# A change to a kernel

A Trainium2 kernel in raw Bass. Each change is traced through the code before it is run; then its result is given, and at the end why.

## The inputs

From the reference program:

~~~python
kernel_name = 'mk_conv_attn_hybrid_d2_conv_nchw512_r2_86bd14'
~~~

The reference program's inputs, by name, type and shape:

~~~text
x: float32 [4, 256, 32, 32]
L0_conv_norm_gamma: float32 [256]
L0_conv_norm_beta: float32 [256]
L0_conv_wq: float32 [256, 256]
L0_conv_bq: float32 [256]
L0_conv_wk: float32 [256, 256]
L0_conv_bk: float32 [256]
L0_conv_wv: float32 [256, 256]
L0_conv_bv: float32 [256]
L0_conv_wp: float32 [256, 256]
L0_conv_bp: float32 [256]
L1_attn_q_w: float32 [256, 256]
L1_attn_k_w: float32 [256, 256]
L1_attn_v_w: float32 [256, 256]
L1_attn_o_w: float32 [256, 256]
L1_attn_gate_w: float32 [512, 256]
L1_attn_up_w: float32 [512, 256]
L1_attn_down_w: float32 [256, 512]
L1_attn_norm1_w: float32 [256]
L1_attn_norm2_w: float32 [256]
L1_ffn_gate_w: float32 [8, 256]
L1_ffn_w1: float32 [8, 1024, 256]
L1_ffn_b1: float32 [8, 1024]
L1_ffn_w2: float32 [8, 256, 1024]
L1_ffn_b2: float32 [8, 256]
~~~

## The kernel

This version passes the check below. Parts that the changes do not touch are left out, as marked.

~~~python
from contextlib import ExitStack
import concourse.bass as bass
from concourse import mybir
F32 = mybir.dt.float32
F32R = mybir.dt.float32r
F16 = mybir.dt.float16
U32 = mybir.dt.uint32
ALU = mybir.AluOpType
ACT = mybir.ActivationFunctionType
AX = mybir.AxisListType
P = 128
B = 4
C = 256
T = 1024
CC = C // P
GROUP = 8
QB = T // P
GQ = 4
NG = QB // GQ
GN_EPS = 1e-6
LN_EPS = 1e-5
class Scope:
# ... lines 23 to 29 left out
    def sem(self, name):
        sem = self.ctx.enter_context(self.nc.semaphore(f"{self.tag}_{name}"))
# ... lines 32 to 62 left out
def prepare_weights(nc, tag, units, ident, fold, further=()):
    with ExitStack() as ctx:
# ... lines 65 to 70 left out
        through = s.ps("through", [P, CC])
# ... lines 72 to 78 left out
        strips = [(u, k) for u, (w, _, _) in enumerate(units) for k in range(w.shape[1] // P)]
# ... lines 80 to 82 left out
        with nc.Block() as block:
            @block.sync
            def _(sp):
                for u, (w, _, _) in enumerate(units):
# ... lines 87 to 91 left out
                for dst, src, sem in further:
                    sp.dma_start(dst, src, allow_slow_non_contiguous=dst.shape[-1] < P).then_inc(sem, 16)
            @block.tensor
            def _(pe):
                for n, (u, k) in enumerate(strips):
# ... lines 97 to 104 left out
                    if k == w.shape[1] // P - 1:
                        pe.wait_ge(turned_full, n + 1)
                        pe.sem_inc(unit_read, 1)
# ... lines 108 to 119 left out
            def _(act):
                for n, (u, k) in enumerate(strips):
# ... lines 122 to 132 left out
            def _(dve):
                for n, (u, k) in enumerate(strips):
# ... lines 135 to 150 left out
class GroupNorm:
    def __init__(self, s, tag, b0, b1, xs, loaded, gb, gb_loaded, group_mean, scale, shift):
        self.b0, self.bs, self.n = b0, slice(b0, b1), b1 - b0
# ... lines 154 to 159 left out
        self.pieces = [(b, c, h) for b in range(b0, b1) for c in range(CC) for h in range(2)]
    def statistics(self, dve, n):
        b, c, h = self.pieces[n]
# ... lines 163 to 165 left out
    def channel_moments(self, dve):
        dve.wait_ge(self.stats_done, len(self.pieces))
# ... lines 168 to 170 left out
        dve.wait_ge(self.stats_done, len(self.pieces) + self.n * CC)
# ... lines 172 to 187 left out
    def affine(self, dve):
# ... lines 189 to 192 left out
        gamma, beta = (self.gb[:, i, :].rearrange("p (b c) -> p b c", b=1).to_broadcast((P, self.n, CC)) for i in range(2))
# ... lines 194 to 198 left out
        dve.wait_ge(self.ready, 1)
def first_group_norm(nc, norm):
    with ExitStack() as ctx:
        s = Scope(nc, ctx, "gn")
        averages = s.ps("averages", [P, norm.n * CC * 2])
        with nc.Block() as block:
            @block.tensor
            def _(pe):
                norm.average(pe, averages[:, :])
            @block.scalar
            def _(act):
                norm.root(act)
            @block.vector
            def _(dve):
                for n in range(len(norm.pieces)):
                    norm.statistics(dve, n)
                norm.channel_moments(dve)
                norm.variance(dve, averages[:, :])
                norm.affine(dve)
def split_product(pe, out, pairs, start=True, stop=True):
    n = 3 * len(pairs)
    k = 0
    for ah, al, bh, bl in pairs:
        for a, b in ((ah, bh), (ah, bl), (al, bh)):
            last = pe.matmul(out, a, b, start=start and k == 0, stop=stop and k == n - 1)
            k += 1
    return last
# ... lines 226 to 232 stand in the diff
        self.raw = [s.sb(f"raw{i}", [P, PIECE]) for i in range(2)]
        self.hi, self.lo = ([s.sb(f"raw_{n}{i}", [P, PIECE], F16) for i in range(2)] for n in ("hi", "lo"))
        self.loaded, self.parts_stored = ([outer.sem(f"{n}{i}") for i in range(2)] for n in ("raw_loaded", "parts_stored"))
        self.scaled, self.hi_done, self.lo_done = (outer.sem(n) for n in ("raw_scaled", "raw_hi_done", "raw_lo_done"))
    def load(self, pool, n):
        pool.dma_start(self.raw[n % 2][:, :], self.splits[n][0]).then_inc(self.loaded[n % 2], 16)
    def run(self, pool, first, last, end):
        for n in range(first, last):
            q, (_, hi_to, lo_to) = n % 2, self.splits[n]
            pool.wait_ge(self.loaded[q], 16 * (n // 2 + 1))
            pool.tensor_scalar(self.raw[q][:, :], self.raw[q][:, :], GAIN, None, ALU.mult).then_inc(self.scaled, 1)
            pool.wait_ge(self.scaled, n + 1)
            if n >= 2:
                pool.wait_ge(self.parts_stored[q], 32 * (n // 2))
            pool.tensor_copy(self.hi[q][:, :], self.raw[q][:, :]).then_inc(self.hi_done, 1)
            pool.wait_ge(self.hi_done, n + 1)
            pool.tensor_tensor(self.lo[q][:, :], self.raw[q][:, :], self.hi[q][:, :], ALU.subtract).then_inc(self.lo_done, 1)
            pool.wait_ge(self.lo_done, n + 1)
            if n + 2 < end:
                self.load(pool, n + 2)
            pool.dma_start(hi_to, self.hi[q][:, :]).then_inc(self.parts_stored[q], 16)
            pool.dma_start(lo_to, self.lo[q][:, :]).then_inc(self.parts_stored[q], 16)
    def stored(self, pool, end):
        for q in range(2):
            pool.wait_ge(self.parts_stored[q], 16 * end)
def conv_attention(nc, xs, x1, scale, shift, norm, w, bias, bias_loaded, fold_bias, ident, token_weights, token_parts, pieces):
    SCALE = float(C) ** -0.5 / CW_GAIN ** 2
    UNITS, LAG = 12, 3
    SLOTS = 4
    STEPS = B * QB
    HALF = QB // 2
    with ExitStack() as ctx:
# ... lines 265 to 268 left out
        v_hi, v_lo = ([s.sb(f"v_{n}{i}", [P, QB, C], F16) for i in range(2)] for n in ("hi", "lo"))
        probs = [s.sb(f"probs{i}", [P, T]) for i in range(2)]
        ph_hi, ph_lo = ([s.sb(f"ph_{n}{i}", [P, T], F16) for i in range(SLOTS)] for n in ("hi", "lo"))
        pt_hi, pt_lo = ([s.sb(f"pt_{n}{i}", [P, QB, P], F16) for i in range(SLOTS)] for n in ("hi", "lo"))
# ... lines 273 to 276 left out
        rowmax, negmax = s.sb("rowmax", [P, QB]), s.sb("negmax", [P, QB])
        rowsum, scaled_sum, rowinv = s.sb("rowsum", [P, QB]), s.sb("scaled_sum", [P, QB]), s.sb("rowinv", [P, QB])
# ... lines 279 to 281 left out
        (bias_scaled, hn_act, hn_ready, unit_full, unit_hi, unit_done, score_full, max_done, neg_done, exp_done, sum_done, inv_done,
         ph_hi_done, ph_lo_done, x_biased, av_full, av_scaled, mixed_done, nat_hi_done, nat_lo_done) = (s.sem(n) for n in (
             "bias_scaled", "hn_act", "hn_ready", "unit_full", "unit_hi", "unit_done", "score_full", "max_done", "neg_done", "exp_done",
# ... lines 285 to 293 left out
        units = [(n, o, h) for n in ("q", "k") for o in range(CC) for h in range(2)] + [("v", n, 0) for n in range(QB // 2)]
# ... lines 295 to 301 left out
        def share(b, i):
            if b + 1 == B or (b == 0 and i < QB - 1):
                return range(0)
            return range(UNITS) if b == 0 else range(UNITS * i // QB, UNITS * (i + 1) // QB)
        with nc.Block() as block:
# ... lines 307 to 346 left out
            def _(pe):
                def unit(b, u):
                    name, o, h = units[u]
                    n = UNITS * b + u
                    if b < 2:
                        if n >= 4:
                            pe.wait_ge(unit_done, n - 3)
                        if b == 1 and u in (2, 3):
                            pe.wait_ge(mixed_done, QB - LAG - u % 2)
# ... lines 356 to 369 left out
                def scores(b, i):
                    if i == 0:
                        pe.wait_ge(unit_done, UNITS * b + QK)
                    if b * QB + i >= 2:
                        pe.wait_ge(exp_done, b * QB + i - 1)
# ... lines 375 to 380 left out
                def weighted(n):
                    b, i, q = n // QB, n % QB, n % SLOTS
# ... lines 383 to 389 left out
                    if n in (QB - LAG, QB - LAG + 1):
# ... lines 391 to 394 left out
                    split_product(pe, avx[n % 2][:, 0, :], [(pt_hi[q][:, j, :], pt_lo[q][:, j, :], v_hi[b % 2][:, j, :], v_lo[b % 2][:, j, :])
                                                            for j in range(QB)]).then_inc(av_full, 1)
# ... lines 397 to 399 left out
                for n in range(STEPS):
                    b, i = n // QB, n % QB
# ... lines 402 to 414 left out
            def _(act):
# ... lines 416 to 425 left out
                def high_part(b, u):
# ... lines 427 to 429 left out
                    if name == "v":
                        if o == 0 and b >= 2:
                            act.wait_ge(av_full, QB * (b - 1))
# ... lines 433 to 436 left out
                def exps(b, i):
                    n = b * QB + i
# ... lines 439 to 441 left out
                    act.activation(probs[i % 2][:, :], score[i % 2][:, :], ACT.Exp, bias=negmax[:, i:i + 1], scale=SCALE,
                                   accum_out=rowsum[:, i:i + 1]).then_inc(exp_done, 1)
                    act.wait_ge(exp_done, n + 1)
# ... lines 445 to 447 left out
                def mix(n):
                    i, g = n % QB, n // HALF
# ... lines 450 to 455 left out
                    act.wait_ge(nat_loaded[c % 2], 16 * (c // 2 + 1))
                    if c >= 2:
                        act.wait_ge(nat_turned[c % 2], 64 * (c // 2))
                    act.activation(nat_hi[c % 2][:, :], nat[c % 2][:, :], ACT.Copy, scale=W_GAIN).then_inc(nat_hi_done, 1)
                normalise(0)
                act.wait_ge(bias_scaled, 1)
                for u in range(UNITS):
                    high_part(0, u)
                for n in range(STEPS):
                    b, i = n // QB, n % QB
                    exps(b, i)
                    if n >= LAG:
                        mix(n - LAG)
                    if n == 4:
                        norm.root(act)
                    if n == 5:
                        act.wait_ge(norm.ready, 1)
                        normalise(1)
                    if n == 6:
                        normalise(2)
                    for u in share(b, i):
                        high_part(b + 1, u)
                    if n in SPLIT_AT:
                        weight_high(SPLIT_AT.index(n))
                    if n == QB + 2:
                        normalise(3)
                for n in range(STEPS - LAG, STEPS):
# ... lines 483 to 489 stand in the diff
                    for c in range(CC):
# ... lines 491 to 496 stand in the diff
                def normalise_lo(b):
                    for c in range(CC):
                        dve.wait_ge(hn_act, 2 * (b * CC + c) + 2)
                        dve.tensor_tensor(hn_lo[b % 2][:, c, :], hn[:, c, :], hn_hi[b % 2][:, c, :], ALU.subtract).then_inc(hn_ready, 1)
                def low_part(b, u):
                    name, o, h = units[u]
                    dve.wait_ge(unit_hi, UNITS * b + u + 1)
                    src = unit_bank(b, u)
                    if name == "v":
                        ts = slice(2 * o, 2 * o + 2)
                        dve.tensor_tensor(v_lo[b % 2][:, ts, :], src.rearrange("p (t d) -> p t d", t=2),
                                          v_hi[b % 2][:, ts, :], ALU.subtract).then_inc(unit_done, 1)
                    else:
                        hi, lo = (part[b % 2][:, o, h * 512:(h + 1) * 512] for part in dest[name])
                        dve.scalar_tensor_tensor(lo, src, qk_bias[:, bias_of[name], o:o + 1], hi, ALU.add, ALU.subtract).then_inc(unit_done, 1)
                def row_max(b, i):
                    n = b * QB + i
                    dve.wait_ge(score_full, n + 1)
                    if n >= 2:
                        dve.wait_ge(exp_done, n - 1)
                    dve.tensor_reduce(rowmax[:, i:i + 1], score[i % 2][:, :], AX.X, ALU.max).then_inc(max_done, 1)
                    dve.wait_ge(max_done, n + 1)
                    dve.tensor_scalar(negmax[:, i:i + 1], rowmax[:, i:i + 1], -SCALE, None, ALU.mult).then_inc(neg_done, 1)
                def weights_lo(n):
                    i = n % QB
                    dve.wait_ge(ph_hi_done, n + 1)
                    dve.scalar_tensor_tensor(ph_lo[n % SLOTS][:, :], probs[i % 2][:, :], P_GAIN, ph_hi[n % SLOTS][:, :],
                                             ALU.mult, ALU.subtract).then_inc(ph_lo_done, 1)
                def inverse(n):
                    i = n % QB
# ... lines 527 to 538 left out
                dve.wait_ge(bias_loaded, 64)
# ... lines 540 to 546 left out
                for n in range(STEPS):
                    b, i = n // QB, n % QB
# ... lines 549 to 564 left out
                    if n == QB + 3:
# ... lines 566 to 574 left out
D = C
H = 8
HD = D // H
# ... lines 578 to 588 left out
def token_block(nc, x1, t2, ident, ident_h, w, t1, mixed, norm1_w, norm2_w, pieces):
    SCALE = 2.0 / (float(HD) ** 0.5 * QK_GAIN ** 2)
    rounds = [(hg, qh) for qh in range(2) for hg in range(H // 4)]
    steps = [(r, kb) for r, (_, qh) in enumerate(rounds) for kb in range(4 * (qh + 1))]
# ... lines 593 to 598 left out
    with ExitStack() as ctx:
        s = Scope(nc, ctx, "block")
        u, h = s.sb("u", [P, NT, D]), s.sb("h", [P, NT, D])
        res = s.sb("res", [P, NT, D])
# ... lines 603 to 605 left out
        qk = s.sb("qk", [P, NT, 2, D])
        x2, h2 = qk[:, :, 0, :], qk[:, :, 1, :]
        v = s.sb("v", [P, NT, D])
# ... lines 609 to 612 left out
        n1, n2 = s.sb("n1", [P, D]), s.sb("n2", [P, D])
# ... lines 614 to 624 left out
        junk, junk_qk = s.sb("junk", [P, D]), s.sb("junk_qk", [P, D])
        squares = [probs[:, i, 2:4, :].rearrange("p a b -> p (a b)") for i in range(2)] + [turned_hi[:, :, :].rearrange("p c t -> p (c t)").bitcast(F32), turned_lo[:, :, :].rearrange("p c t -> p (c t)").bitcast(F32)]
        bank = s.ps("bank", [P, 8, 512])
        names = ("half_inv", "half_attn", "half_hi", "half_lo", "consts", "x_loaded0", "x_loaded1", "x_loaded2", "x_loaded3", "norm_loaded", "stats_done", "front_scal", "front_act", "late_scal", "late_act", "res_done", "u_done", "h_done",
                 "hsq_done", "h_full", "hT_hi", "hT_lo", "qkv_full", "qk_copied", "v_copied", "gsq_done", "fac_done",
                 "scaled", "squared", "summed", "stack_hi", "stack_dup", "stack_lo", "stack_x", "turned0", "turned1",
                 "score_full", "exp_done", "av_step", "inv_done", "attn_done", "aT_hi", "aT_lo",
                 "o_full", "x2_done", "x2sq_done", "h2_done", "h2_full", "h2T_hi", "h2T_lo", "gate_full", "silu_done", "ffprod_done",
                 "ff_hi_done", "ff_lo_done", "down_full", "o_added", "t2_done", "t2_stored", "log_done", "alpha_done", "passed")
        S = {n: s.sem(n) for n in names}
        FRONT_DVE, FRONT_ACT, LATE_DVE = 19, 6, 4
        def o_bank(pr):
            return 6 + pr if pr < 2 else 2 + pr
        def h_bank(b, pr):
            return ((5, 4, 5, 4) if isinstance(b, int) and b == 0 else (5, 5, 4, 4))[pr]
        def h2_bank(pr):
            return (4, 4, 5, 5)[pr]
        def attn_buf(r):
            return mixed[:, r % 2, :]
        with nc.Block() as block:
            @block.gpsimd
            def _(pool):
                pool.memset(ones[:, :], 1.0).then_inc(S["consts"], 1)
                pool.memset(later[:, :], 0.0).then_inc(S["consts"], 1)
                pool.memset(barrier[:, :], 0.0).then_inc(S["consts"], 1)
                for slot in range(2):
                    pool.memset(stack[:, slot, :, :, :, 3, :], 0.0).then_inc(S["consts"], 1)
                pool.wait_ge(S["consts"], 5)
                pool.affine_select(out=later[:, :], in_=later[:, :], compare_op=ALU.is_ge, fill=-BARRIER, base=0,
                                   pattern=[[1, P]], channel_multiplier=-1).then_inc(S["consts"], 1)
                pool.affine_select(out=barrier[:, :], in_=barrier[:, :], compare_op=ALU.not_equal, fill=BARRIER, base=0,
                                   pattern=[[-1, P]], channel_multiplier=1).then_inc(S["consts"], 1)
                for slot in range(2):
                    pool.memset(stack[:, slot, 0, :, :, 3, 2:4], 1.0).then_inc(S["consts"], 1)
                    pool.memset(stack[:, slot, 1, :, :, 3, 0:2], 1.0).then_inc(S["consts"], 1)
                def second_high(b):
                    for pr in range(PAIRS):
                        pool.wait_ge(S["stack_hi"], b * 3 * PAIRS + (3 * pr + 1))
                        pool.sem_inc(S["passed"], 1)
                        st = stack[:, pr % 2, 0, :, :, :, :]
# ... lines 665 to 671 stand in the diff
                pieces.stored(pool, len(pieces.splits))
            CONSTS = 11
            @block.sync
            def _(sp):
                def load(b, pr):
                    sp.wait_ge(S["res_done"], b * PAIRS)
                    sp.dma_start(t1[:, 2 * pr:2 * pr + 2, :], x1.rearrange("b (n t p) d -> b n p t d", p=P, t=2)[b, pr]).then_inc(S[f"x_loaded{pr}"], 16)
                def store(b, prs):
                    for pr in prs:
                        sp.wait_ge(S["t2_done"], b * PAIRS + (pr + 1))
                        sp.dma_start(t2.rearrange("(b n t p) d -> b n p t d", p=P, t=2, n=PAIRS)[b, pr],
                                     res[:, 2 * pr:2 * pr + 2, :]).then_inc(S["t2_stored"], 16)
                def turn(b, pr):
                    sp.wait_ge(S["stack_x"], b * PAIRS + (pr + 1))
                    sp.wait_ge(S["stack_dup"], b * PAIRS + (pr + 1))
                    if pr == 0 and (not isinstance(b, int) or b > 0):
                        sp.wait_ge(S["score_full"], b * 2 * NS)
                    sp.sem_inc(S["passed"], 1)
                    for t in (2 * pr, 2 * pr + 1):
                        for side in range(2):
                            sp.dma_start_transpose(qkT[:, side, :, t * P:(t + 1) * P],
                                                   stack[:, pr % 2, side, t % 2, :, :, :].rearrange("p h g d -> p (h g d)")).then_inc(S[f"turned{pr % 2}"], 16)
                for pr in range(PAIRS):
                    load(0, pr)
                for dst, src in ((n1, norm1_w), (n2, norm2_w)):
                    sp.dma_start(dst[:, :], src.rearrange("(a d) -> a d", a=1).to_broadcast((P, D))).then_inc(S["norm_loaded"], 16)
                for pr in range(PAIRS):
# ... lines 699 to 712 left out
            def _(pe):
# ... lines 714 to 735 left out
                def attention(b, nb):
# ... lines 737 to 742 left out
                    def scores(m):
# ... lines 744 to 749 left out
                        for p in range(2):
                            n = 2 * m + p
                            if n >= 2:
                                pe.wait_ge(S["exp_done"], b * 2 * NS + n - 1)
# ... lines 754 to 760 left out
                    def weigh(m):
# ... lines 762 to 765 left out
                        pe.wait_ge(S["exp_done"], b * 2 * NS + 2 * m + 2)
# ... lines 767 to 799 left out
                def output(b, pr):
# ... lines 801 to 806 left out
                    for t in range(2):
                        toks = slice((2 * pr + t) * P, (2 * pr + t + 1) * P)
                        last = split_product(pe, bank[:, o_bank(pr), t * D:(t + 1) * D],
# ... lines 810 to 829 left out
                def down(b, pr):
# ... lines 831 to 837 left out
                    for t in range(2):
                        own = slice((2 * pr + t) % 4 * P, ((2 * pr + t) % 4 + 1) * P)
                        last = split_product(pe, bank[:, 4 + pr % 2, t * D:(t + 1) * D],
# ... lines 841 to 912 left out
            def _(act):
# ... lines 914 to 947 left out
                def stack_high(b, pr):
# ... lines 949 to 956 left out
                    for t in range(2):
                        act.activation(stack[:, pr % 2, 1, t, :, 0:2, :],
                                       qk[:, 2 * pr + t, 1, :].rearrange("p (h g d) -> p h g d", h=H, g=1).to_broadcast((P, H, 2, HD)),
                                       ACT.Copy).then_inc(S["stack_hi"], 1)
                def attention(b, nb):
                    for m in range(NS):
                        q0 = first_query(m)
                        act.wait_ge(S["av_step"], b * NS + max(m - 1, 0))
                        for p in range(2):
# ... lines 966 to 968 left out
                            act.activation(probs[:, m % 2, 2 * p:2 * p + 2, q0:512], src, ACT.Exp, scale=SCALE).then_inc(S["exp_done"], 1)
# ... lines 970 to 1005 left out
                def last_aT(b):
                    hg, qh = rounds[NR - 1]
                    for half, (attn_sem, hi_sem) in enumerate((("half_attn", "half_hi"), ("attn_done", "aT_hi"))):
# ... lines 1009 to 1098 left out
            def _(dve):
# ... lines 1100 to 1104 left out
                def statistics(b):
# ... lines 1106 to 1111 left out
                    dve.sem_inc(S["passed"], 1)
# ... lines 1113 to 1140 left out
                def v_copy(b, t):
                    dve.wait_ge(S["qkv_full"], b * 2 * NT + (2 * t + 2))
                    dve.tensor_scalar(v[:, t, :], bank[:, 7, 0:D], UNGAIN, None, ALU.mult).then_inc(S["v_copied"], 1)
# ... lines 1144 to 1169 left out
                alphas = alpha[:, :].rearrange("p (t a) -> p t a", a=1).to_broadcast((P, NT, 2))
# ... lines 1171 to 1194 left out
                def scale_qk(b, pr):
                    ts = slice(2 * pr, 2 * pr + 2)
                    dve.tensor_tensor(qk[:, ts, :, :].rearrange("p t s d -> p (t s) d"), qk[:, ts, :, :].rearrange("p t s d -> p (t s) d"),
                                      fac[:, ts, :].rearrange("p t s -> p (t s)").rearrange("p (n a) -> p n a", a=1).to_broadcast((P, 4, D)), ALU.mult).then_inc(S["scaled"], 1)
                def stack_low(b, pr):
# ... lines 1200 to 1216 left out
                    for side in range(2):
# ... lines 1218 to 1220 left out
                        last = dve.scalar_tensor_tensor(x[:, :, :, 1], sq, -0.5, x[:, :, :, 0], ALU.mult, ALU.subtract)
# ... lines 1222 to 1248 left out
                def last_round(b):
# ... lines 1250 to 1252 left out
                    for half, (inv_sem, attn_sem) in enumerate((("half_inv", "half_attn"), ("inv_done", "attn_done"))):
# ... lines 1254 to 1259 left out
                    for half, (hi_sem, lo_sem) in enumerate((("half_hi", "half_lo"), ("aT_hi", "aT_lo"))):
# ... lines 1261 to 1276 left out
                def mean_square(b, half):
                    dve.wait_ge(S["x2sq_done"], b * NT + (half + 1) * NT // 2)
                    ts = slice(half * NT // 2, (half + 1) * NT // 2)
                    dve.tensor_scalar(mean_sq[:, ts], hsq2[:, ts], 1.0 / D, F32_EPS, ALU.mult, ALU.add).then_inc(LS, 1)
# ... lines 1281 to 1425 left out
E_N = 8
HID = 1024
HC = HID // P
# ... lines 1429 to 1435 left out
ROW = 2 * D + 16
# ... lines 1437 to 1441 left out
def route_and_experts(nc, acc, rows, ident, gate_w, w1_parts, w2_parts, b1, b2, w1T, w2T, w_loaded, expert_of, block_of):
    PER = TILES // TURNS
    t2 = acc[0:B * T, :]
    with ExitStack() as ctx:
        s = Scope(nc, ctx, "moe")
        shared = s.sb("shared", [P, 3 * PER * D + PER * ROW // 2])
        tok = [shared[:, i * PER * D:(i + 1) * PER * D].rearrange("p (t d) -> p t d", t=PER) for i in range(3)]
        tok.append(tok[0])
        ends = s.sb("ends", [P, PER, ROW], F16)
        xrow = [shared[:, 3 * PER * D:].bitcast(F16).rearrange("p (t r) -> p t r", t=PER), ends]
# ... lines 1452 to 1454 left out
        y = [ends[:, :, :].rearrange("p t r -> p (t r)").bitcast(F32)[:, i * GT * D:(i + 1) * GT * D].rearrange("p (t d) -> p t d", t=GT) for i in range(2)]
        b1T, b2r = s.sb("b1T", [P, E_N, HC]), s.sb("b2r", [P, E_N, D])
# ... lines 1457 to 1472 left out
        before, all_ones = s.sb("before", [P, P], F16), s.sb("all_ones", [P, P], F16)
# ... lines 1474 to 1479 left out
        diff, ratio = s.sb("diff", [P, PER]), s.sb("ratio", [P, PER])
        wt = s.sb("wt", [P, 2, TOPK, PER])
        count = s.sb("count", [P, E_N])
        cmp = s.sb("cmp", [P, E_N, REGION])
        groups_e, rest_e = s.sb("groups_e", [P, E_N]), s.sb("rest_e", [P, E_N])
        esc = s.sb("esc", [P, 2, E_N])
        cmp_s, hop_s = s.sb("cmp_s", [1, GROUPS, E_N - 1]), s.sb("hop_s", [1, GROUPS, E_N - 1])
        sum_s, at_s = s.sb("sum_s", [1, GROUPS]), s.sb("at_s", [1, GROUPS])
        hbank = s.ps("hbank", [P, HC, GS])
        ybank = [s.ps(f"ybank{i}", [P, GT, D]) for i in range(2)]
        xbank = [s.ps(f"xbank{i}", [P, 512]) for i in range(2)]
        lbank, pbank = (hbank[:, c, 0:PER * E_N].rearrange("p (t e) -> p t e", e=E_N) for c in (6, 4))
        cbank = hbank[:, 2, 0:E_N]
        names = ("consts", "gate_loaded", "tok0", "tok1", "tok2", "tok3", "xT0", "xT1", "meta0", "meta1", "meta2", "meta3",
                 "stats_done", "var_done", "root_done", "rstd_done", "x_done", "x_hi", "x_lo", "xT_full", "xT_copied",
                 "logit_full", "logit_copied", "top_done", "idx_done", "choice_kept", "oh_done", "member_done", "added_done", "sofar_done",
                 "exp_done", "ratio_done", "weight0_done", "weights_set", "placed", "based", "picked_done", "summed", "pos_done", "numbered",
                 "second_set", "first0", "first1", "second", "counted", "tail_known", "blank_zeroed", "blank_ready", "filled", "kept", "plan", "planned",
                 "bias_loaded", "h_full", "gelu_done", "hi_done", "lo_done", "y_full", "ysum_done", "y_done", "added", "passed")
        S = {n: s.sem(n) for n in names}
        t2_v = t2.rearrange("(a t p) d -> a p t d", p=P, t=PER)
        CONSTS = 10
        HALF = PER // 2
        meta_v = rows[:, D:D + 2].bitcast(F32).rearrange("(n t p) r -> n p t r", p=P, t=GT)
        split_v = rows.bitcast(F16)[:, 0:2 * D].rearrange("(n q) d -> n q d", q=GS)
        def all_tiles(eng, step):
            for j in range(3):
# ... lines 1507 to 1512 stand in the diff
        assert (GROUPS - 3) % 4 == 0
        def early(j, n):
            return isinstance(j, int) and j < n
        with nc.Block() as block:
            @block.sync
            def _(sp):
                for a in range(3):
                    sp.dma_start(tok[a][:, :, :], t2_v[a]).then_inc(S[f"tok{a}"], 16)
                    if a == 0:
                        for k in range(CC):
                            sp.dma_start(gT[:, k, :], gate_w[:, k * P:(k + 1) * P].rearrange("e p -> p e"),
                                         allow_slow_non_contiguous=True).then_inc(S["gate_loaded"], 16)
                for e in range(E_N):
                    if e == 1:
                        sp.wait_ge(S["x_lo"], 1)
                        sp.wait_ge(S["xT_full"], PER)
                        sp.dma_start(tok[3][:, :, :], t2_v[3]).then_inc(S["tok3"], 16)
                    for part in range(2):
                        sp.dma_start_transpose(w1T[:, e, part, :, :], w1_parts[part, e]).then_inc(w_loaded, 16)
                        sp.dma_start_transpose(w2T[:, e, part, :, :], w2_parts[part, e]).then_inc(w_loaded, 16)
                def step(j, r):
                    if not early(j, 2):
                        sp.wait_ge(S["h_full"], (j - 1) * (HC // 2))
                    at = sp.value_load(block_of[0:1, bass.ds(j, 1)], min_val=0, max_val=BLOCKS - 1)
                    sp.dma_start_transpose(rowT[r % 2][:, :, :], split_v[at]).then_inc(S[f"xT{r % 2}"], 16)
                    if not early(j, 4):
                        sp.wait_ge(S["added"], (j - 3) * (16 * GT))
# ... lines 1540 to 1548 left out
                sp.wait_ge(S["planned"], 1)
# ... lines 1550 to 1557 left out
            def _(pool):
# ... lines 1559 to 1561 left out
                for q in range(2):
                    pool.memset(xrow[q][:, :, 2 * D + 4:ROW], 0.0).then_inc(S["consts"], 1)
# ... lines 1564 to 1573 left out
                pool.iota(blank[:, :, 2 * D:2 * D + 2].bitcast(U32), pattern=[[P, GT], [0, 1]], base=B * T, channel_multiplier=1).then_inc(S["blank_ready"], 1)
                for a in range(TURNS):
# ... lines 1576 to 1578 left out
                    pool.iota(xrow[q][:, :, 2 * D:2 * D + 2].bitcast(U32).rearrange("p t a -> p (t a)"), pattern=[[P, PER]],
# ... lines 1580 to 1587 left out
                    for half in range(2):
                        ts = slice(half * HALF, (half + 1) * HALF)
                        pool.wait_ge(S[f"first{half}"], (a + 1) * HALF * 16)
                        pool.tensor_copy(xrow[q][:, ts, 2 * D + 2:2 * D + 4].bitcast(F32)[:, :, 0], wt[:, q, 1, ts]).then_inc(S["second_set"], 1)
# ... lines 1592 to 1595 left out
                def step(j, r):
# ... lines 1597 to 1599 left out
                    pool.sem_inc(S["passed"], 1)
# ... lines 1601 to 1606 left out
            def _(pe):
# ... lines 1608 to 1614 left out
                def places(a):
# ... lines 1616 to 1622 left out
                    pe.matmul(pbank[:, :, :], all_ones[:, :], sofar[:, a:a + 1, :].to_broadcast((P, PER, E_N)),
# ... lines 1624 to 1642 left out
                pe.wait_ge(S["kept"], 1)
# ... lines 1644 to 1648 left out
                    pe.wait_ge(S[f"xT{q}"], (j - q) * 8 + 16)
                    for c in range(HC):
                        if c % 2 == 0 and not early(j, 1):
                            pe.wait_ge(S["gelu_done"], j * HC - (HC - 2 - c))
                        n = 0
                        for wp, xp in ((0, 0), (0, 1), (1, 0)):
                            for k in range(CC):
                                last = pe.matmul(hbank[:, c, :], w1T[:, e, wp, k, c * P:(c + 1) * P], rowT[q][:, xp * CC + k, :],
                                                 start=n == 0, stop=n == 5)
                                n += 1
                        if c % 2 == 1:
                            last.then_inc(S["h_full"], 1)
                def down(j, r):
                    q, e = r % 2, expert(j)
                    pe.wait_ge(S["lo_done"], j + 1)
                    if not early(j, 2):
                        pe.wait_ge(S["ysum_done"], j - 1)
                    for t in range(GT):
                        n = 0
                        for c in range(HC):
                            for hp, wp in ((0, 0), (0, 1), (1, 0)):
                                last = pe.matmul(ybank[q][:, t, :], (hid_hi, hid_lo)[hp][q][:, c, t * P:(t + 1) * P], w2T[:, e, wp, c, :],
                                                 start=n == 0, stop=n == 3 * HC - 1)
                                n += 1
                    last.then_inc(S["y_full"], 1)
                def step(j, r):
                    up(j, r)
                    if not early(j, 1):
                        down(j - 1, (r - 1) % 4)
                pe.wait_ge(S["planned"], 1)
                pe.wait_ge(S["based"], TURNS)
                pe.wait_ge(w_loaded, 16 * 4 * E_N)
                all_tiles(pe, step)
# ... lines 1682 to 1689 stand in the diff
                def exps(a):
                    act.wait_ge(S["choice_kept"], 2 * (a + 1))
                    act.wait_ge(S["weights_set"], a)
                    act.activation(ratio[:, :], diff[:, :], ACT.Exp).then_inc(S["exp_done"], 1)
                root(0)
                for a in range(TURNS):
                    for i in range(PER):
                        act.wait_ge(S["xT_full"], a * PER + i + 1)
                        if a or i > 1:
                            act.wait_ge(S["logit_full"], a * PER + i - 1)
                        act.activation(xT[:, i % 2, :, :], xbank[i % 2][:, 0:CC * P].rearrange("p (c q) -> p c q", c=CC), ACT.Copy).then_inc(S["xT_copied"], 1)
                        if i == 1:
                            act.wait_ge(S["x_done"], (a + 1) * PER)
                            if a >= 2:
                                act.wait_ge(S["second"], (a - 1) * PER * 16)
                            act.activation(xrow[a % 2][:, :, 0:D], tok[a][:, :, :], ACT.Copy, scale=GAIN).then_inc(S["x_hi"], 1)
# ... lines 1706 to 1711 stand in the diff
                act.wait_ge(S["bias_loaded"], 32)
                def step(j, r):
                    q = r % 2
                    e = act.value_load(expert_of[0:1, bass.ds(j, 1)], min_val=0, max_val=E_N - 1)
                    if not early(j, 2):
                        act.wait_ge(S["lo_done"], j - 1)
                    for c in range(HC):
                        act.wait_ge(S["h_full"], j * (HC // 2) + (c // 2 + 1))
                        act.activation(hid[q][:, c, :], hbank[:, c, :], ACT.Gelu, bias=b1T[:, e, c:c + 1],
                                       scale=1.0 / (GAIN * GAIN)).then_inc(S["gelu_done"], 1)
                all_tiles(act, step)
            @block.vector
            def _(dve):
                def variance(a):
                    dve.wait_ge(S[f"tok{a}"], 16)
                    for i in range(PER):
                        dve.bn_stats(stats[:, i, :], tok[a][:, i, :]).then_inc(S["stats_done"], 1)
                    dve.wait_ge(S["stats_done"], a * 2 * PER + PER)
                    for i in range(PER):
                        dve.bn_aggr(mv[:, i, :], stats[:, i, :]).then_inc(S["stats_done"], 1)
                    dve.wait_ge(S["stats_done"], (a + 1) * 2 * PER)
                    dve.tensor_scalar(va[:, :], mv[:, :, 1], LN_EPS, None, ALU.add).then_inc(S["var_done"], 1)
                def normalise(a):
                    dve.wait_ge(S["root_done"], a + 1)
                    dve.reciprocal(va[:, :], vb[:, :]).then_inc(S["rstd_done"], 1)
                    dve.wait_ge(S["rstd_done"], a + 1)
                    for i in range(PER):
                        dve.tensor_scalar(tok[a][:, i, :], tok[a][:, i, :], mv[:, i, 0:1], va[:, i:i + 1], ALU.subtract, ALU.mult).then_inc(S["x_done"], 1)
                def low_parts(a):
                    dve.wait_ge(S["x_hi"], a + 1)
                    dve.scalar_tensor_tensor(xrow[a % 2][:, :, D:2 * D], tok[a][:, :, :], GAIN, xrow[a % 2][:, :, 0:D], ALU.mult, ALU.subtract).then_inc(S["x_lo"], 1)
# ... lines 1743 to 1755 left out
                def members(a):
                    if a:
                        dve.wait_ge(S["placed"], a)
                    dve.tensor_tensor(oh[:, :, :, :].rearrange("p t k e -> p (t k) e"),
                                      idxf[:, :, :].rearrange("p t k -> p (t k)").rearrange("p (n a) -> p n a", a=1).to_broadcast((P, PER * TOPK, E_N)),
                                      iota_e[:, :].rearrange("p (a e) -> p a e", a=1).to_broadcast((P, PER * TOPK, E_N)), ALU.is_equal).then_inc(S["oh_done"], 1)
# ... lines 1762 to 1768 left out
                def token_weights(a):
# ... lines 1770 to 1772 left out
                    dve.wait_ge(S["exp_done"], a + 1)
# ... lines 1774 to 1778 left out
                    dve.tensor_copy(xrow[q][:, :, 2 * D + 2:2 * D + 4].bitcast(F32)[:, :, 0], wt[:, q, 0, :]).then_inc(S["weight0_done"], 1)
                    dve.wait_ge(S["weight0_done"], 3 * a + 3)
                    dve.sem_inc(S["weights_set"], 1)
                def positions(a):
                    dve.wait_ge(S["placed"], a + 1)
                    dve.tensor_tensor(place[:, :, :], pbank[:, :, :], base_e[:, :].rearrange("p (a e) -> p a e", a=1).to_broadcast((P, PER, E_N)), ALU.add).then_inc(S["based"], 1)
                    dve.wait_ge(S["based"], a + 1)
                    dve.tensor_tensor(picked[:, :, :, :], oh[:, :, :, :],
                                      place[:, :, :].rearrange("p t (a e) -> p t a e", a=1).to_broadcast((P, PER, TOPK, E_N)), ALU.mult).then_inc(S["picked_done"], 1)
# ... lines 1788 to 1792 left out
                def group_counts(done, of, edges, compare):
                    dve.wait_ge(S["counted"], done)
                    dve.tensor_copy(count[:, :], cbank).then_inc(S["kept"], 1)
                    dve.wait_ge(S["kept"], done)
                    dve.tensor_tensor(cmp[:, :, :], count[:, :].rearrange("p (e a) -> p e a", a=1).to_broadcast((P, E_N, REGION)),
                                      edges[:, :].rearrange("p (a t) -> p a t", a=1).to_broadcast((P, E_N, REGION)), compare).then_inc(plan, 1)
# ... lines 1799 to 1814 left out
                def assign(g0, g1, upto, hops, first):
# ... lines 1816 to 1818 left out
                    dve.tensor_tensor(cmp_g, num_g.rearrange("p (s a) -> p s a", a=1).to_broadcast((1, G, E_N - 1)),
                                      upto[0:1, 0:E_N - 1].rearrange("p (a e) -> p a e", a=1).to_broadcast((1, G, E_N - 1)), ALU.is_ge).then_inc(plan, 1)
                    dve.wait_ge(plan, n + 1)
                    dve.tensor_tensor(hop_g, cmp_g, hops[0:1, 0:E_N - 1].rearrange("p (a e) -> p a e", a=1).to_broadcast((1, G, E_N - 1)), ALU.mult).then_inc(plan, 1)
# ... lines 1823 to 1854 left out
                    dve.wait_ge(plan, n + 1)
                    dve.tensor_copy(tail_at[:, :], tail_f[0:1, :]).then_inc(S["tail_known"], 1)
                    dve.tensor_tensor(more_e[:, :], groups_e[:, :], taken[:, :], ALU.subtract).then_inc(plan, 1)
                    at[0] = n + 2
                    upto = running_sum(more_e)
                    n = at[0]
                    dve.tensor_tensor(room[:, 0:E_N - 1], taken[:, 1:E_N], taken[:, 0:E_N - 1], ALU.subtract).then_inc(plan, 1)
                    dve.tensor_scalar(full_e[:, :], more_e[:, :], -1.0, float(REGION + 1), ALU.mult, ALU.add).then_inc(plan, 1)
                    dve.wait_ge(plan, n + 2)
                    dve.tensor_tensor(rest_e[:, 0:E_N - 1], room[:, 0:E_N - 1], full_e[:, 0:E_N - 1], ALU.add).then_inc(plan, 1)
                    at[0] = n + 3
                    dve.wait_ge(plan, at[0])
                    assign(EARLY_GROUPS, GROUPS, upto, rest_e, taken[0:1, 0:1])
                at = [0]
                dve.wait_ge(S["consts"], CONSTS)
                variance(0)
                normalise(0)
                for a in range(TURNS):
                    low_parts(a)
                    if a + 1 < TURNS:
                        variance(a + 1)
                    choose(a)
                    members(a)
                    if a + 1 < TURNS:
                        normalise(a + 1)
                    token_weights(a)
                    positions(a)
# ... lines 1882 to 1887 stand in the diff
                dve.wait_ge(S["bias_loaded"], 32)
                def split(j, r):
                    q = r % 2
                    dve.wait_ge(S["gelu_done"], (j + 1) * HC)
                    dve.tensor_scalar(hid_hi[q][:, :, :], hid[q][:, :, :], HID_GAIN, None, ALU.mult).then_inc(S["hi_done"], 1)
                    dve.wait_ge(S["hi_done"], j + 1)
                    dve.scalar_tensor_tensor(hid_lo[q][:, :, :], hid[q][:, :, :], HID_GAIN, hid_hi[q][:, :, :], ALU.mult, ALU.subtract).then_inc(S["lo_done"], 1)
                def out(j, r):
                    q = r % 2
                    e = dve.value_load(expert_of[0:1, bass.ds(j, 1)], min_val=0, max_val=E_N - 1)
                    dve.wait_ge(S["y_full"], j + 1)
                    if not early(j, 2):
                        dve.wait_ge(S["added"], (j - 1) * (16 * GT))
                    elif j == 0:
                        dve.wait_ge(S["second"], TURNS * PER * 16)
                    dve.scalar_tensor_tensor(y[q][:, :, :], ybank[q][:, :, :], 1.0 / (GAIN * HID_GAIN),
                                             b2r[:, bass.ds(e, 1), :].to_broadcast((P, GT, D)), ALU.mult, ALU.add).then_inc(S["ysum_done"], 1)
                    dve.wait_ge(S["ysum_done"], j + 1)
                    dve.wait_ge(S[f"meta{r}"], (j - r) * 4 + 16)
                    for t in range(GT):
                        last = dve.tensor_scalar(y[q][:, t, :], y[q][:, t, :], meta[r][:, t, 1:2], None, ALU.mult)
                    last.then_inc(S["y_done"], 1)
                def step(j, r):
                    if not early(j, 2):
                        out(j - 2, (r - 2) % 4)
                    split(j, r)
                all_tiles(dve, step)
# ... lines 1915 to 1917 left out
def write_out(nc, acc, out, ident):
    PER = T // P
    with ExitStack() as ctx:
        s = Scope(nc, ctx, "out")
        tok = [s.sb(f"tok{i}", [P, PER, D]) for i in range(B)]
        res = [s.sb(f"res{i}", [P, CC, T]) for i in range(2)]
        bank = [s.ps(f"bank{i}", [P, 512]) for i in range(4)]
# ... lines 1925 to 1929 left out
        with nc.Block() as block:
# ... lines 1931 to 1947 left out
            def copies(eng, copy, sem, parity):
                for b in range(B):
                    if b >= 2:
                        eng.wait_ge(stored[b % 2], 16 * CC * (b // 2))
                    for n in range(parity, UN, 2):
                        c, h = n // 2, n % 2
                        eng.wait_ge(full, b * UN + n + 1)
# ... lines 1955 to 1970 left out
def build(nc, x, p, out):
    x1 = nc.dram_tensor("x1_scratch", (B, T, C), F32).ap()
    acc = nc.dram_tensor("acc_scratch", (B * T + GT * P, D), F32).ap()
    rows = nc.dram_tensor("rows_scratch", (BLOCKS * GS, ROW // 2), U32).ap()
    w1_parts = nc.dram_tensor("w1_parts", (2, E_N, HID, D), F16).ap()
    w2_parts = nc.dram_tensor("w2_parts", (2, E_N, D, HID), F16).ap()
    splits = []
    for whole_w, parts in ((p["L1_ffn_w1"], w1_parts), (p["L1_ffn_w2"], w2_parts)):
        pieces = [m.rearrange("e a b -> (e a b)").rearrange("(n p f) -> n p f", p=P, f=PIECE) for m in (whole_w, parts[0], parts[1])]
        splits += [tuple(m[n] for m in pieces) for n in range(E_N * HID * D // (P * PIECE))]
    with ExitStack() as whole:
# ... lines 1982 to 1985 left out
        pieces = WeightPieces(s, outer, splits)
# ... lines 1987 to 1990 left out
        for n, k, f in (("qkv", CC, 3 * D), ("o", CC, D), ("gate", CC, FF), ("up", CC, FF), ("down", FC, D)):
            parts[n] = [shared[:, at + i * k * f:at + (i + 1) * k * f].rearrange("p (k f) -> p k f", k=k) for i in range(2)]
            at += 2 * k * f
        token_parts = {**{n: [part[:, :, i * D:(i + 1) * D] for part in parts["qkv"]] for i, n in enumerate("qkv")},
# ... lines 1995 to 1997 left out
        with ExitStack() as ctx:
# ... lines 1999 to 2006 left out
            loads[CC:CC] = [(gb[:, i, :], p[f"L0_conv_norm_{n}"].rearrange("(c p) -> p c", p=P), gb_loaded) for i, n in enumerate(("gamma", "beta"))]
            bias, bias_loaded = s.sb("bias", [P, 4, CC]), s.sem("bias_loaded")
            loads[CC:CC] = [(bias[:, i, :], p[f"L0_conv_b{n}"].rearrange("(c p) -> p c", p=P), bias_loaded) for i, n in enumerate("qkvp")]
            norms = [GroupNorm(s, f"gn{i}", b0, b1, xs, x_loaded, gb, gb_loaded, group_mean, scale, shift) for i, (b0, b1) in enumerate(((0, 1), (1, B)))]
# ... lines 2011 to 2013 left out
            fold = (p["L0_conv_wv"], out_parts, w["v"], bias[:, 2, :], bias[:, 3, :], fold_bias, bias_loaded)
# ... lines 2015 to 2017 left out
            conv_attention(nc, xs, x1, scale, shift, norms[1], w, bias, bias_loaded, fold_bias, ident,
                           token_weights, token_parts, pieces)
            s.clear()
        token_block(nc, x1, acc[0:B * T, :], ident, ident_h, parts, t1, mixed, p["L1_attn_norm1_w"], p["L1_attn_norm2_w"], pieces)
        front.close()
        with ExitStack() as ctx:
            s = Scope(nc, ctx, "l2")
            w1T, w2T = s.sb("w1T", [P, E_N, 2, CC, HID], F16), s.sb("w2T", [P, E_N, 2, HC, D], F16)
# ... lines 2026 to 2030 left out
_INS = ["x"] + [f"L0_conv_{n}" for n in ("norm_gamma", "norm_beta", "wq", "bq", "wk", "bk", "wv", "bv", "wp", "bp")] \
    + [f"L1_attn_{n}" for n in ("q_w", "k_w", "v_w", "o_w", "gate_w", "up_w", "down_w", "norm1_w", "norm2_w")] \
    + [f"L1_ffn_{n}" for n in ("gate_w", "w1", "b1", "w2", "b2")]
# ... lines 2034 to 2047 left out
~~~

## The check

Each version is built for the chip and then run in the instruction-level simulator with its race detector on. The run must end, and the outputs must be finite and agree with the reference within bounds. A version can fail by a data race, a semaphore race, a deadlock, NaN or inf, wrong values, a read of memory that it has not written, or a refusal by the build. The simulator fills memory that was never written with NaN and refuses most reads of bytes that still belong to an earlier tile.

## Change 1, to the kernel above

~~~diff
--- before.py
+++ after.py
@@ -226,7 +226,7 @@
 CW_GAIN = 16.0
 P_GAIN = 4096.0
 PIECE = 1024
-EARLY = 24
+EARLY = 18
 class WeightPieces:
     def __init__(self, s, outer, splits):
         self.splits = splits
@@ -483,7 +483,7 @@
                     mix(n)
             @block.gpsimd
             def _(pool):
-                ends = (0, 5, 7, 11, EARLY)
+                ends = (0, 5, 7, 9, 9)
                 pieces.load(pool, 0)
                 pieces.load(pool, 1)
                 for b in range(B):
@@ -491,6 +491,9 @@
                         pool.wait_ge(hn_act, 2 * (b * CC + c) + 1)
                         pool.tensor_scalar(xs[:, b, c, :], xs[:, b, c, :], fold_bias[:, c:c + 1], None, ALU.add).then_inc(x_biased, 1)
                     pieces.run(pool, ends[b], ends[b + 1], EARLY)
+                for i, n in enumerate(range(ends[B], EARLY)):
+                    pool.wait_ge(exp_done, QB + 4 + 2 * i)
+                    pieces.run(pool, n, n + 1, EARLY)
                 pieces.stored(pool, EARLY)
             @block.vector
             def _(dve):
@@ -665,7 +668,7 @@
                         pool.tensor_copy(st[:, :, :, 2, :], st[:, :, :, 0, :]).then_inc(S["stack_dup"], 1)
                 pieces.load(pool, EARLY)
                 pieces.load(pool, EARLY + 1)
-                late_ends = (EARLY, EARLY + 3, EARLY + 6, *(len(pieces.splits) for _ in range(2)))
+                late_ends = (EARLY, EARLY + 5, EARLY + 10, *(len(pieces.splits) for _ in range(2)))
                 for b in range(B):
                     second_high(b)
                     pieces.run(pool, late_ends[b], late_ends[b + 1], len(pieces.splits))
@@ -1507,6 +1510,7 @@
                 step(j, j)
             later_tiles(eng, step)
         def later_tiles(eng, step):
+            eng.wait_ge(S["planned"], 2)
             with eng.Fori(0, (GROUPS - 3) // 4) as i:
                 for r in range(4):
                     step(i * 4 + (3 + r), (3 + r) % 4)
@@ -1682,8 +1686,6 @@
                 down(GROUPS - 1, (GROUPS - 1) % 4)
             @block.scalar
             def _(act):
-                act.dma_start(b1T[:, :, :], b1.rearrange("e (c p) -> p e c", p=P), allow_slow_non_contiguous=True).then_inc(S["bias_loaded"], 16)
-                act.dma_start(b2r[:, :, :], b2.rearrange("(a e) d -> a e d", a=1).to_broadcast((P, E_N, D))).then_inc(S["bias_loaded"], 16)
                 def root(a):
                     act.wait_ge(S["var_done"], a + 1)
                     act.activation(vb[:, :], va[:, :], ACT.Sqrt).then_inc(S["root_done"], 1)
@@ -1706,6 +1708,9 @@
                     if a + 1 < TURNS:
                         root(a + 1)
                     exps(a)
+                    if a == 1:
+                        act.dma_start(b1T[:, :, :], b1.rearrange("e (c p) -> p e c", p=P), allow_slow_non_contiguous=True).then_inc(S["bias_loaded"], 16)
+                        act.dma_start(b2r[:, :, :], b2.rearrange("(a e) d -> a e d", a=1).to_broadcast((P, E_N, D))).then_inc(S["bias_loaded"], 16)
                 act.wait_ge(S["planned"], 1)
                 act.wait_ge(S["x_lo"], TURNS)
                 act.wait_ge(S["second"], (TURNS - 1) * PER * 16)
@@ -1882,6 +1887,7 @@
                     if a + 1 == EARLY_TURNS:
                         dve.wait_ge(S["numbered"], 1)
                         early_groups()
+                        dve.sem_inc(S["planned"], 1)
                 late_groups()
                 dve.wait_ge(S["pos_done"], TURNS)
                 dve.sem_inc(S["planned"], 1)
~~~

### Trace

1. Hunks in order.
 - `EARLY` goes from 24 to 18, a count of weight pieces.
 - `ends` becomes (0, 5, 7, 9, 9). A new gpsimd loop over n = 9..17 waits on `exp_done`. It touches `raw`, `raw_hi/lo`, `parts_stored`.
 - `late_ends` becomes (18, 23, 28, 32, 32).
 - `later_tiles` gains `eng.wait_ge(S["planned"], 2)`.
 - Two bias DMAs into `b1T` and `b2r` move behind `exps(1)` on ScalarE's queue.
 - DVE adds `dve.sem_inc(S["planned"], 1)` after `early_groups()`, so the old increment becomes the second.

2. Pieces in the conv block. Are all pieces run exactly once? There are 8·1024·256/(128·1024) = 16 per matrix, 32 in all. Batches run 0–4, 5–6, 7–8 and an empty range, then 9..17 singly. Loads 0 and 1 are primed; each run loads n+2 while n+2 < 18, so piece 15 loads 17 and pieces 16 and 17 load nothing. `stored(pool, 18)` waits for 16·18 = 288 on each slot, and each slot has 9 pieces × 32 = 288. The counts agree.

3. Can the new waits hang? `pool.wait_ge(exp_done, QB + 4 + 2 * i)` gives 12, 14, ..., 28 for i = 0..8. `exp_done` reaches 32. Before this loop the pool has finished all four batches of `x_biased`, so no printed engine wait needs a later pool instruction of this block. No cycle appears.

4. Pieces in the token block. Slot parity: 18 is even, so pieces 18 and 19 go to slots 0 and 1, which `stored` has drained. Piece 18 waits for `loaded[0]` at 16·10 = 160, after nine earlier loads. Ranges are 18–22, 23–27, 28–31 and empty, and the last stored target is 16·32 = 512 = 16 pieces × 32. `raw[q]` is reloaded only behind `lo_done`. This hunk closes.

5. Bias DMAs. `b1T` and `b2r` have their own `s.sb` allocations. Total increments are still 32, and both act and dve wait for `bias_loaded` 32 before use. In the act loop `exps(1)` waits only for `choice_kept` and `weights_set`, neither of which needs the bias. The move is harmless.

6. Counting `planned`. DVE adds 1 at `a + 1 == EARLY_TURNS` and 1 after `late_groups()`, reaching 2 before DVE's own `all_tiles`. So DVE's new wait is met by its own earlier increments. The others may take steps 0, 1 and 2, then wait for `planned` 2. DVE's late work needs `counted` from PE, whose printed order puts the planning work ahead of `pe.wait_ge(S["planned"], 1)`. No hang follows. The waits are thresholds on a count rising from one engine.

7. What did `planned` 1 cover before? It came after `late_groups()` and `pos_done`, so every DVE read of the planning banks was finished. Now it covers only the early part. Each place where an engine starts tile 0 needs its other waits read.
 - ScalarE still waits `x_lo` TURNS and `second` (TURNS-1)·PER·16.
 - DVE stays in its own order.
 - PE waits `planned` 1, then `based` TURNS, then `w_loaded` 16·4·8 = 512.

8. PSUM layout. `hbank` is `[P, HC, GS]`, with HC = 8. `lbank` and `pbank` are its columns c = 6 and c = 4, and `cbank = hbank[:, 2, 0:E_N]`. `based` TURNS follows DVE's last read of `pbank`: `tensor_tensor(place, pbank, ...)` carries that increment, so c = 4 is covered. Its turn's choice came earlier on DVE, and that work on the logits precedes `placed`. The question left is `cbank`.

9. `cbank` is read by `group_counts`: `dve.wait_ge(S["counted"], done)`, then `dve.tensor_copy(count[:, :], cbank).then_inc(S["kept"], 1)`. The code uses it for the early plan and again for the late plan; PE's `pe.wait_ge(S["kept"], 1)` fits a second count overwriting the first only after that first copy. The late copy therefore raises `kept` to 2. On DVE it stands after `positions(TURNS-1)`, hence after the instruction that sets `based` to TURNS.

10. PE in `up(0)`: it waits for `xT0` at 16, then loops c = 0..7. `early(0, 1)` is true, so the `gelu_done` waits are skipped. At c = 2 it issues `pe.matmul(hbank[:, 2, :], ...)` with `start` true, on the bytes of `cbank`. Could the late copy still be outstanding? After the change PE's conditions are `planned` 1 (early plan), `based` TURNS (before the late copy), `w_loaded` (weight DMAs) and `xT0`. None of the printed ones follows `kept` 2. In the old code `planned` 1 followed the whole of `late_groups()` and did.

11. Could `xT0` carry the order? Sync's step 0 loads the row block after its own `planned` 1; the printed step has no wait for tile 0 on later planning. Lines around that call and at the head of `up` are left out; an unseen wait on `filled` or `kept` would close it. The separate `later_tiles` function suggests some engine treats the first three tiles apart. A long `w_loaded` wait may separate the accesses in time, but it orders nothing against DVE.

12. Consequence. The Trainium skill's PSUM page says a TensorE write and a VectorE read of one bank and quadrant must be kept apart by semaphores, since the hardware does not arbitrate. The overlap is on identical bytes: `cbank` written by tile 0's third column while the late count may still be waiting for its copy. If the matmul lands first, the late plan would also take wrong counts.

13. Forecast weighing. The piece schedule, bias move and counting of `planned` close. The open fault is PE's tile-0 write to `hbank[:, 2, :]` against DVE's late read of `cbank`, unordered on the printed lines. It is expected to be reported as a data race before any numbers are compared; the doubt lies in the omitted sync and PE lines.

Verdict before the run: it fails with a data race (chance of passing: 36 in 100).

### Result

The version failed with a data race.

~~~text
PsumBankConflict: PSUM bank conflict (core 0): PE WRITE(moe_hbank) and the earlier DVE READ(moe_hbank) both use PSUM bank 1, partitions 0-31, and nothing orders them: the earlier instruction is DVE instruction #1224 and engine PE is only synchronized with DVE instructions through #1220.
Prior Instruction I-14356 : DVE TensorCopy wait:S[moe_counted]>=2 out=[dt.float32@moe_count_set:[[8, 128], [1, 8]]] in=[dt.float32@moe_hbank_set+512:[[2048, 128], [1, 8]]]  update:S[moe_kept]++1
Current Instruction I-10396 :  PE Matmult out=[dt.float32@moe_hbank_set+512:[[2048, 128], [1, 256]]] in=[dt.float16@moe_rowT0_set:[[1024, 128], [1, 256]], dt.float16@l2_w1T_set:R[PE_tmp_10394][[32768, 128], [1, 128]]] start_tensor_calc=True stop_tensor_calc=False tile_size=(128, 128) tile_position=(0, 0) 
~~~

## Trying a fix

Step 10 found it: PE I-10396 writes `moe_hbank_set+512`, bank 1, where DVE I-14356 (#1224) reads the late count; PE is ordered only through #1220. The earlier `planned` increment removed that order. PE must wait for this copy's increment, `kept` 2, before tile 0; no other engine writes these bytes.

~~~diff
--- before.py
+++ after.py
@@ -1682,4 +1682,5 @@
                 pe.wait_ge(S["planned"], 1)
                 pe.wait_ge(S["based"], TURNS)
+                pe.wait_ge(S["kept"], 2)
                 pe.wait_ge(w_loaded, 16 * 4 * E_N)
                 all_tiles(pe, step)
~~~

The copy's completion raises `kept` to 2, so every tile matmul now follows the last read of `cbank`. DVE reaches that copy from PE's counting work, which precedes the new wait, so no cycle is expected. The early release by `planned` 1 stays. The remaining risk is a hidden second fault: sync and gpsimd may start tiles before late scatters or plans finish, and their waits stand on left-out lines. A pass is more likely than not. Chance of passing: 77 in 100.

The patched version passed the check.

The run confirms that `kept` 2 orders tile 0's matmuls behind the late copy, and the check ends clean (not run on a chip). The patch cures the fault and leaves the change whole. It gives up overlap of columns `c` = 0 and 1 with that copy; a wait just before `c` = 2, which was not run here, should keep it. That PE's counting precedes the wait, and that no other engine writes these bytes, rests partly on left-out lines.

## Why change 1 failed

The deciding rule is the Trainium skill's PSUM page: TensorE and VectorE accesses to one bank and quadrant must be kept apart by semaphores. Before the change the sole `planned` increment, after `late_groups()`, protected the copy. By that page an overlap on a chip raises `PSUM_COLLISION`, and the reader mostly gets wrong data; no chip run shows how often the two meet.

The trace in hindsight. Steps 9 and 10 decided it and hold. Step 11 left a doubt on omitted lines around sync and the head of `up`; the message settles it against an unseen wait. Step 12's "identical bytes" is confirmed by the two operands' common start. The patched version passed, so the forecast's worry about a second fault behind the first did not come true in this check.

To carry over. When a semaphore increment is added earlier so that a wait passes sooner, list every read and write the old increment followed, including reads of planning results held in PSUM banks that later matmuls reuse. For each one that the work released sooner can conflict with, find another wait that orders the two.
